# A change to a kernel

A Trainium2 kernel in raw Bass. Each change is traced through the code before it is run; then its result is given, and at the end why.

## The inputs

From the reference program:

~~~python
kernel_name = 'mk_conv_seq_d4_conv_nhwc256_r2_e030a0'
~~~

The reference program's inputs, by name, type and shape:

~~~text
x: float32 [4, 64, 128, 128]
L0_conv_w1: float32 [16, 64]
L0_conv_bn1_gamma: float32 [16]
L0_conv_bn1_beta: float32 [16]
L0_conv_bn1_mean: float32 [16]
L0_conv_bn1_var: float32 [16]
L0_conv_x_min: float32 [16, 4]
L0_conv_x_max: float32 [16, 4]
L0_conv_y_min: float32 [16, 4]
L0_conv_y_max: float32 [16, 4]
L0_conv_bn2_gamma: float32 [64]
L0_conv_bn2_beta: float32 [64]
L0_conv_bn2_mean: float32 [64]
L0_conv_bn2_var: float32 [64]
L1_conv_ln1_w: float32 [4, 64]
L1_conv_ln1_b: float32 [4, 64]
L1_conv_ln2_w: float32 [4, 64]
L1_conv_ln2_b: float32 [4, 64]
L1_conv_w1: float32 [4, 2, 64, 64]
L1_conv_w2: float32 [4, 2, 64, 64]
L1_conv_b1: float32 [4, 2, 64]
L1_conv_b2: float32 [4, 2, 64]
L1_conv_mlp_w1: float32 [4, 64, 256]
L1_conv_mlp_b1: float32 [4, 256]
L1_conv_mlp_w2: float32 [4, 256, 64]
L1_conv_mlp_b2: float32 [4, 64]
L2_conv_w1: float32 [16, 64]
L2_conv_bn1_gamma: float32 [16]
L2_conv_bn1_beta: float32 [16]
L2_conv_bn1_mean: float32 [16]
L2_conv_bn1_var: float32 [16]
L2_conv_x_min: float32 [16, 4]
L2_conv_x_max: float32 [16, 4]
L2_conv_y_min: float32 [16, 4]
L2_conv_y_max: float32 [16, 4]
L2_conv_bn2_gamma: float32 [64]
L2_conv_bn2_beta: float32 [64]
L2_conv_bn2_mean: float32 [64]
L2_conv_bn2_var: float32 [64]
L3_conv_w1: float32 [16, 64]
L3_conv_bn1_gamma: float32 [16]
L3_conv_bn1_beta: float32 [16]
L3_conv_bn1_mean: float32 [16]
L3_conv_bn1_var: float32 [16]
L3_conv_x_min: float32 [16, 4]
L3_conv_x_max: float32 [16, 4]
L3_conv_y_min: float32 [16, 4]
L3_conv_y_max: float32 [16, 4]
L3_conv_bn2_gamma: float32 [64]
L3_conv_bn2_beta: float32 [64]
L3_conv_bn2_mean: float32 [64]
L3_conv_bn2_var: float32 [64]
~~~

## The kernel

This version passes the check below. Parts that the changes do not touch are left out, as marked.

~~~python
from contextlib import ExitStack
import numpy as np
import concourse.bass as bass
from concourse import mybir
F32 = mybir.dt.float32
F16 = mybir.dt.float16
I32 = mybir.dt.int32
ALU = mybir.AluOpType
ACT = mybir.ActivationFunctionType
AX = mybir.AxisListType
P = 128
B, C = 4, 64
NB = 4
K = C // NB
HALF = P // 2
L = 4
HID = 256
HC = HID // P
KW = P // 2 + 1
THR = 0.01
BANK = 512
UNITS = 4 * B
RING = 8
U_ROWS = HALF // 4
U_CHUNKS = U_ROWS * P // BANK
# ... lines 26 to 32 left out
def constants():
# ... lines 34 to 41 left out
    kh = row_frequencies()
    out[DFT_H] = out[DFT_H][:, kh]
    quarter = HALF // 2
    even, odd, low, mid = kh[:HALF], kh[HALF:], n[:quarter], np.arange(P - quarter + 1, P + 1)
    out[DFT_HI][:HALF, 0:HALF] = np.hstack([np.sin(turn[even][:, mid % P]), np.cos(turn[even][:, low])])
    out[DFT_HI][:HALF, quarter - 1] = np.cos(turn[even, quarter])
    out[DFT_HI][HALF:, 0:HALF] = np.hstack([np.cos(turn[odd][:, low]), np.sin(turn[odd][:, mid % P])])
    out[DFT_HI][HALF:, HALF - 1] = np.sin(turn[odd, P - quarter])
# ... lines 50 to 58 left out
    mirror = mirror[kh][:, kh]
# ... lines 60 to 75 left out
def box_layer(nc, layer, const, w, turns, src, dst, zd, s_par, s_z_out):
    tag = f"box{layer}"
    par_before, z_before = 16 * layer * N_PAR, layer * 16 * UNITS // 4
    with ExitStack() as ctx:
        def sb(name, shape):
            return ctx.enter_context(nc.sbuf_tensor(f"{tag}_{name}", shape, F32))
        def psum(name):
            return ctx.enter_context(nc.psum_tensor(f"{tag}_{name}", [P, BANK], F32))
        def sem(name):
            return ctx.enter_context(nc.semaphore(f"{tag}_{name}"))
        banks = [psum(f"bank{i}") for i in range(8)]
# ... lines 87 to 97 left out
        zs = sb("zs", [P, 4, BANK])
# ... lines 99 to 139 left out
        with nc.Block() as block:
            @block.sync
            def _(sp):
# ... lines 143 to 148 left out
                def load_x(k, u):
                    for b in range(B):
                        sp.dma_start(x[:, u, b], src["pcq"](b)[:, bass.ds(k * NB, NB), :]).then_inc(s_x_ld[u], 16)
# ... lines 152 to 168 left out
                def group(i):
                    for l in range(steps(i)):
# ... lines 171 to 176 left out
                        sp.dma_start(dst(b)[:, bass.ds((i * 3 + u) * NB, NB), :], o[:, l % 4]).then_inc(s_out[l % 4], 16)
# ... lines 178 to 181 left out
            def _(pool):
# ... lines 183 to 190 left out
                def store_unit(t):
                    b, part = divmod(t, UNITS // B)
                    pool.wait_ge((s_z_dve, s_z_act)[t % 2], t // 2 + 1)
                    to = zd[b].rearrange("k (t j r) q -> t j k (r q)", t=UNITS // B, j=2 * U_CHUNKS)[part]
                    pool.dma_start(to, zs[:, t % 4, :]).then_inc(s_z_out[t % 4], 16)
                def make_raw(i, u):
                    if not is_first_group(i):
                        pool.wait_ge(s_taps, i * 3 + u - 2)
                    for axis in range(2):
                        e = edges[:, axis, :, bass.ds((i * 3 + u) * NB, NB)]
# ... lines 201 to 219 left out
            def _(dve):
                n = [0]
                V = nc.vector
                def make_taps(i, u, part):
# ... lines 224 to 228 left out
                    elif part == 1:
# ... lines 230 to 232 left out
                        V.tensor_copy(affine_k[:, u], affine[:, :, bass.ds(k * NB, NB)])
# ... lines 234 to 344 left out
            def _(pe):
# ... lines 346 to 351 left out
                for t in range(UNITS):
# ... lines 353 to 355 left out
                    for j in range(U_CHUNKS):
                        mm = nc.tensor.matmul(banks[z_banks[t % 4]][j * 2 * K:(j + 1) * 2 * K, :], w1bd[:],
                                              xc[:, t % RING, j * BANK:(j + 1) * BANK], start=True, stop=True)
                    mm.then_inc(s_z_mm, 1)
# ... lines 360 to 372 left out
                def second(i, l):
# ... lines 374 to 383 left out
                    for j in range(NB):
                        h, t = half1[:, l % 2, j, :], taps[:, u, 1, j, :]
                        mm = nc.tensor.matmul(banks[2 + l % 3][:, j * P:(j + 1) * P], t if turns else h,
                                              h if turns else t, start=True, stop=True)
                    mm.then_inc(s_f2, 1)
# ... lines 389 to 400 left out
def box_rows(nc, layer, const, w, src, dst, zd, table, kept, s_early, s_early_par, s_last, s_par, s_z_out):
# ... lines 402 to 404 left out
    with ExitStack() as ctx:
        def sb(name, shape):
            return ctx.enter_context(nc.sbuf_tensor(f"{tag}_{name}", shape, F32))
        def psum(name):
            return ctx.enter_context(nc.psum_tensor(f"{tag}_{name}", [P, BANK], F32))
        def sem(name):
            return ctx.enter_context(nc.semaphore(f"{tag}_{name}"))
        banks = [psum(f"bank{i}") for i in range(8)]
# ... lines 413 to 426 left out
        work = sb("work", [P, 16, BANK])
# ... lines 428 to 447 left out
        with nc.Block() as block:
            @block.sync
            def _(sp):
# ... lines 451 to 458 left out
                def load_taps(k):
                    for a in range(2):
                        first = table[a * C + k * NB:a * C + (k + 1) * NB, :]
                        stretch = bass.AP(first.tensor, first.offset, [[1, P], [2 * P, NB], [1, P]])
# ... lines 463 to 483 left out
            def _(pool):
# ... lines 485 to 492 left out
                def store_unit(t):
                    b, g = divmod(t, UNITS // B)
                    pool.wait_ge((s_z_dve, s_z_act)[t % 2], t // 2 + 1)
                    to = zd[b].rearrange("(g r j) k q -> g (j k) r q", g=UNITS // B, j=8)[g]
                    pool.dma_start(to, four(zs[:, t % 4])).then_inc(s_z_out[t % 4], 16)
# ... lines 498 to 628 left out
            def _(pe):
                for t in range(UNITS + 1):
# ... lines 631 to 634 left out
                    if t < UNITS:
# ... lines 636 to 640 left out
                        for j in range(4):
                            if t >= 1:
                                pe.wait_ge((s_rows_act, s_rows_dve)[j % 2], 2 * t - 1 + j // 2)
                            for r in range(4):
                                h = P - 2 - 32 * g - 8 * r - 2 * j
                                mm = nc.tensor.transpose(banks[turn_banks[j]][:, r * P:(r + 1) * P],
                                                         x[:, b, h:h + 2].rearrange("p h c -> p (h c)"), ident[:])
                            mm.then_inc(s_turn, 1)
                    u = t - 1
                    if u >= 0:
# ... lines 651 to 656 left out
                        for j in range(4):
                            mm = nc.tensor.matmul(banks[z_banks[u % 2]][j * 2 * K:(j + 1) * 2 * K, :], w1bd[:],
                                                  rows[:, u % 2, j], start=True, stop=True)
                        mm.then_inc(s_z_mm, 1)
# ... lines 661 to 696 left out
HB = 8
BLOCKS = P // HB
SH = 2 * HB
LOADS = 4
INVERSES = HALF // HB
SETS = 4
RUNS = B * L
# ... lines 704 to 713 left out
def fresh_count(n):
    return sum(fresh(m) for m in range(-2, n) if m + 2 < RUNS)
# ... lines 716 to 719 left out
FORWARD_SLOT, SPECTRUM_SLOT, BACKWARD_SLOT = 19, 23, 44
# ... lines 721 to 723 left out
def parts_before(slot):
# ... lines 725 to 728 left out
    if slot <= BACKWARD_SLOT:
        return min(U_SPECTRUM + slot - SPECTRUM_SLOT, U_BACKWARD)
    if slot <= NEXT_SLOTS[0]:
        return U_BACKWARD + 2 * (slot - BACKWARD_SLOT)
# ... lines 733 to 747 left out
def has_second(number):
    return 0 <= number < SETS * RUNS
def has_first(number):
    return 0 <= number < SETS * RUNS
FIRST_ROOT, END_ROOT = -7, SETS * RUNS - 1
# ... lines 753 to 791 left out
        ins = V.scalar_tensor_tensor(out=r, in0=total, scalar=1.5 * CUBIC, in1=r, op0=ALU.add, op1=ALU.mult)
    n[0] += 1
    return ins.then_inc(step, 1)
def afno_layers(nc, const, w, src, dst, kept, early, s_early, s_early_par, s_last):
    with ExitStack() as ctx:
        def sb(name, shape, dtype=F32):
            return ctx.enter_context(nc.sbuf_tensor(f"a_{name}", shape, dtype))
        def sem(name):
            s = ctx.enter_context(nc.semaphore(f"a_{name}"))
            sems.append(s)
            return s
        def psum(name, cols=BANK):
            return ctx.enter_context(nc.psum_tensor(f"a_{name}", [P, cols], F32))
        sems = []
        wide = psum("wide", 2 * BANK)
        turned, result = psum("turned"), psum("result")
        pair = [ctx.enter_context(nc.psum_tensor(f"a_pair{i}", [P, 2 * BANK], F32)) for i in range(2)]
        bank = [pair[i // 2][:, i % 2 * BANK:(i % 2 + 1) * BANK] for i in range(4)]
        images = kept["images"]
        x = images[:, B - 1].rearrange("p (h c) -> p h c", c=C)
        y = [images[:, i].rearrange("p (c q) -> p c q", q=P) for i in range(2)]
        taken = [0]
        def third(cols):
            a = taken[0]
            taken[0] += cols
            assert taken[0] <= P * C
            return images[:, 2, a:a + cols]
        g = sb("g", [P, KW, 2, C])
        iy = g[:].rearrange("p k r c -> p (k r) c")
        hidden = third(2 * HC * 2 * BANK).rearrange("p (r j q) -> p r j q", r=2, j=HC)
        delta = third(BANK)
        y2, yc = (third(2 * BANK).rearrange("p (r q) -> p r q", r=2) for _ in range(2))
        sq = sb("sq", [P, SH, C])
        odd = sb("odd", [P, HB, C])
        upper = sb("upper", [P, C, SH])
        stage = sb("stage", [P, 2, SH, C])
        xf = sb("xf", [P, BANK])
        o1 = sb("o1", [P, BANK])
        o2 = sb("o2", [P, 3, 4, 2, C])
        mag = sb("mag", [P, 2, 4, 2, C])
        ends = sb("ends", [P, 2, 2, C])
        stat = sb("stat", [P, 4, SETS, 2, 2 * SH])
        ident = kept["ident"]
        dft_w = kept["dft_w"]
        dft_h, dft_hi, idft_e, idft_o, sym_e, sym_o = (
            sb(n, [P, P]) for n in ("dft_h", "dft_hi", "idft_e", "idft_o", "sym_e", "sym_o"))
        mix1_fold, mix2 = sb("mix1_fold", [P, L, P]), sb("mix2", [P, L, P])
        mix1_b, mix1_b0 = sb("mix1_b", [P, L]), sb("mix1_b0", [P, L])
        mix2_b = sb("mix2_b", [P, L, 2 * C])
        up_fold, up_b, up_b2 = third(L * HID).rearrange("p (l q) -> p l q", l=L), sb("up_b", [P, L, HC]), sb("up_b2", [P, L, HC])
        down, down_b = third(L * HC * C).rearrange("p (l j c) -> p l j c", l=L, j=HC), sb("down_b", [P, L])
        ln1, ln2 = sb("ln1", [P, L, 2]), sb("ln2", [P, L, 2])
        room = hidden[:].rearrange("p r j q -> p (r j q)")
        mix1, mix1_s = (room[:, i * L * P:(i + 1) * L * P].rearrange("p (l q) -> p l q", l=L) for i in range(2))
        up, up_s = (room[:, (2 + 2 * i) * L * P:(4 + 2 * i) * L * P].rearrange("p (l q) -> p l q", l=L) for i in range(2))
        centre = room[:, 6 * L * P:6 * L * P + P]
        s_const, s_wscaled, s_wfold, s_wready = (sem(n) for n in ("const", "wscaled", "wfold", "wready"))
        s_w = sem("w")
        s_raw = [sem(f"raw{i}") for i in range(2)]
        s_spill, s_reload = [sem(f"spill{i}") for i in range(8)], [sem(f"reload{i}") for i in range(8)]
        s_stage_out = [sem(f"stage_out{i}") for i in range(2)]
        s_stage = sem("stage")
        s_step, s_act_step = sem("step"), sem("act_step")
        s_sq, s_sq_read, s_root, s_y, s_fold = (sem(n) for n in ("sq", "sq_read", "root", "y", "fold"))
        s_zero, s_fw, s_g_dve, s_g_act = (sem(n) for n in ("zero", "fw", "g_dve", "g_act"))
        s_fh, s_xf, s_mix1, s_o1, s_mix2, s_o2 = (sem(n) for n in ("fh", "xf", "mix1", "o1", "mix2", "o2"))
        s_top, s_masked, s_sym, s_ends = (sem(n) for n in ("top", "masked", "sym", "ends"))
        s_ih, s_first_half, s_iy = sem("ih"), sem("first_half"), sem("iy")
        s_iw, s_odd, s_even, s_x, s_x_up = (sem(n) for n in ("iw", "odd", "even", "x", "x_up"))
        s_y2, s_tr, s_yc, s_up, s_hid, s_down, s_delta, s_back, s_res = (
            sem(n) for n in ("y2", "tr", "yc", "up", "hid", "down", "delta", "back", "res"))
        def four(a):
            return a.rearrange("p (a b) -> p a b", a=4)
        def rows(a):
            return a.rearrange("p (h c) -> p h c", c=C)
        def squares_of(r, kind, u):
            return mag[:].rearrange("p t k r c -> p (t k r) c") if in_mag(r, kind, u) else sq[:]
        def o1_of(j):
            return odd[:].rearrange("p h c -> p (h c)") if j % 2 else o1[:]
        def first_half_of(i):
# ... lines 872 to 879 stand in the diff
            return 16 * (n + 1) * len(strip_pieces(k, u))
        def staged(k, u, n):
            i = stored_count(n)
            return 16 * (SETS * i + k + 1 + (i + 1 if u else 0))
        def strip_of(n, k, u):
            row = strip_row(k, u)
            return stage[:, u] if fresh(n) and n > -2 else x[:, row:row + SH]
        def copy_spectrum(i, copy, negate, eng, step, count):
            ps, cs = four(bank[i % 4]), slice(4 * i, 4 * i + 4)
            re, im = ps[:, :, 0:KW].rearrange("p c k -> p k c"), ps[:, :, KW:P].rearrange("p c k -> p k c")
            copy(g[HALF:P, 1:KW - 1, 0, cs], im[HALF:P])
            chain(eng, step, count, negate(g[HALF:P, :, 1, cs], re[HALF:P]))
            copy(g[0:HALF + 1, :, 0, cs], re[0:HALF + 1])
            return copy(g[0:HALF + 1, 1:KW - 1, 1, cs], im[0:HALF + 1])
        def periods():
            for n in range(-2, RUNS + 1):
                for q in range(BLOCKS if n < RUNS else 2):
                    yield n, q
        def parts(n, q, s, inverse, forward, spectrum, backward):
            for u in parts_in(q, s):
                if u < U_FORWARD:
                    if 0 <= n < RUNS:
                        inverse(n, INVERSES // 2 + u)
                elif 0 <= n + 1 < RUNS:
                    if u < U_SPECTRUM:
                        forward(n + 1, u - U_FORWARD)
                    elif u < U_BACKWARD:
                        spectrum(n + 1, u - U_SPECTRUM)
                    elif u < U_NEXT:
                        backward(n + 1, u - U_BACKWARD)
                    else:
                        inverse(n + 1, u - U_NEXT)
        with nc.Block() as block:
            @block.sync
            def _(sp):
                def load_raw(n):
                    if n >= 0:
                        sp.wait_ge(s_iw, INVERSES * n + 1)
                    for i in range(LOADS):
                        cs = slice(i * C // LOADS, (i + 1) * C // LOADS)
                        sp.dma_start(y[n % 2][:, cs, :], src[image_of(n + 2)][:, cs, :]).then_inc(s_raw[n % 2], 16)
                def spill(n, k, u):
                    row = strip_row(k, u)
                    sp.wait_ge(s_res, BLOCKS * n + 4 * k + 2 * u + 2)
                    for a, h, m in strip_pieces(k, u):
                        sem = s_last if (n, k, u) == (RUNS - 1, SETS - 1, 1) else s_spill[2 * k + u]
                        sp.dma_start(dst[image_of(n)][:, h:h + m], x[:, row + a:row + a + m]).then_inc(sem, 16)
                def store_stage(n, k, u):
                    sp.wait_ge(s_stage, 2 * (SETS * fresh_count(n) + k) + u + 1)
                    for a, h, m in strip_pieces(k, u):
                        sp.dma_start(dst[image_of(n + 2)][:, h:h + m], stage[:, u, a:a + m]).then_inc(s_stage_out[u], 16)
                def reload(n, k, u):
                    row = strip_row(k, u)
                    sp.wait_ge(s_spill[2 * k + u], spilled(k, u, n - 1))
                    if not fresh(n - 1) and has_first(SETS * (n + 1) + k):
                        sp.wait_ge(s_y, 2 * (SETS * (n + 1) + k) + u + 1)
                    if layer_of(n) == 0:
                        sp.wait_ge(s_stage_out[u], staged(k, u, n - 2))
                    for a, h, m in strip_pieces(k, u):
                        sp.dma_start(x[:, row + a:row + a + m], dst[image_of(n)][:, h:h + m]
                                     ).then_inc(s_reload[2 * k + u], 16)
                load_raw(-2)
                for t, i in ((ident, IDENT), (dft_w, DFT_W), (dft_h, DFT_H), (dft_hi, DFT_HI), (idft_e, IDFT_E),
                             (idft_o, IDFT_O), (sym_e, SYM_E), (sym_o, SYM_O)):
                    sp.dma_start(t[:], const[i]).then_inc(s_const, 16)
                load_raw(-1)
                for n, q in periods():
                    if (n, q) == (RUNS - 1, 4):
                        sp.wait_ge(s_iw, INVERSES * n + 1)
                        with nc.allow_non_contiguous_dma("small parameters"):
                            for to, what in early:
                                sp.dma_start(to, what).then_inc(s_early_par, 16)
                        for i in range(2):
                            sp.dma_start(images[:, i], dst[i].rearrange("w h c -> w (h c)")).then_inc(s_early[i], 16)
                    if q == 0 and n >= 0 and n + 2 < RUNS and fresh(n):
                        load_raw(n)
                    if q % 4 == 3 and 0 <= n < RUNS:
                        spill(n, q // 4, 0)
                    if q % 4 == 3 and -1 <= n and n + 2 < RUNS and fresh(n):
                        store_stage(n, q // 4, 0)
                    if q % 4 == 3:
                        m, k = (n, q // 4 - 1) if q >= 4 else (n - 1, SETS - 1)
                        if 1 <= m + 1 < RUNS:
                            for u in range(2):
                                reload(m + 1, k, u)
                    if q % 4 == 0:
                        m, k = (n, q // 4 - 1) if q else (n - 1, SETS - 1)
                        if -1 <= m and m + 2 < RUNS and fresh(m):
                            store_stage(m, k, 1)
                    if q % 4 == 1:
                        m, k = (n, q // 4 - 1) if q > 1 else (n - 1, SETS - 1)
                        if 0 <= m < RUNS:
                            spill(m, k, 1)
                for k in range(SETS):
                    for u in range(2):
                        if (k, u) != (SETS - 1, 1):
                            sp.wait_ge(s_spill[2 * k + u], spilled(k, u, RUNS - 1))
            @block.gpsimd
            def _(pool):
                G = nc.gpsimd
                with nc.allow_non_contiguous_dma("small weights"):
# ... lines 981 to 994 left out
                    for j in range(HC):
# ... lines 996 to 1015 left out
                def normalise(i):
# ... lines 1017 to 1020 left out
                    row, r = block_row(i % BLOCKS), (i // 4 - 1) % SETS
# ... lines 1022 to 1024 left out
                def next_y(n, k, u):
# ... lines 1026 to 1032 left out
                    to = upper[:] if u else y[n % 2][:, :, SH * k:SH * k + SH]
                    G.tensor_tensor(to, strip_of(n, k, u).rearrange("p h c -> p c h"), std.broadcast_to([P, C, SH]),
# ... lines 1035 to 1051 left out
                def masked(n, j):
# ... lines 1053 to 1057 left out
                    if j > 0:
                        for r in range(2):
                            to = slice(r * HALF + kw + lo, r * HALF + kw + 4)
                            ins = G.tensor_tensor(y[n % 2][:, :, to].rearrange("p c k -> p k c"), o2[:, j % 3, lo:4, r],
                                                  mask[:, lo:4], ALU.mult)
                    ins.then_inc(s_masked, 1)
                for n, q in periods():
                    Q = BLOCKS * n + q
                    m, k = (n, q // 4 - 1) if q >= 4 else (n - 1, SETS - 1)
                    comes = -2 <= m and m + 2 < RUNS
                    for s in range(4):
                        parts(n, q, s, inverse, other, spectrum, other)
                        if s == 0 and 0 <= Q + 2 < BLOCKS * RUNS:
# ... lines 1071 to 1079 left out
                        if q < 2 and s == 1 and -2 <= n - 1 and n + 1 < RUNS:
                            fold(n - 1, SETS - 2, q)
            @block.vector
            def _(dve):
# ... lines 1084 to 1094 left out
                def fold_weights():
                    for l in range(L):
                        dve.wait_ge(s_wfold, l + 1)
                        V.tensor_copy(mix1_fold[:, l], bank[l][:, 0:P])
                        V.tensor_copy(up_fold[:, l], bank[l][:, P:P + HID])
                        V.scalar_tensor_tensor(out=mix1_b0[:, l:l + 1], in0=bank[l][:, P + HID:P + HID + 1], scalar=float(P),
                                               in1=mix1_b[:, l:l + 1], op0=ALU.mult, op1=ALU.add)
                        V.tensor_tensor(up_b2[:, l], bank[l][:, P + HID + 1:P + HID + 1 + HC], up_b[:, l], ALU.add
                                        ).then_inc(s_wready, 1)
                def inverse(n, j):
                    ev, od = rows(bank[2 * (j % 2)]), rows(bank[2 * (j % 2) + 1])
# ... lines 1106 to 1130 left out
                def spectrum(n, t):
# ... lines 1132 to 1137 left out
                    if 0 <= j < N_CHUNK:
# ... lines 1139 to 1142 left out
                        V.tensor_tensor(o2[:, j % 3, 0:k].rearrange("p k r c -> p k (r c)"), four(bank[3])[:, 0:k],
                                        mix2_b[:, layer_of(n), None, :].broadcast_to([P, k, P]), ALU.add
                                        ).then_inc(s_o2, 1)
                    if t == 10:
                        dve.wait_ge(s_sym, n + 1)
                        V.tensor_copy(m1[:, :, 0:KW:KW - 1].rearrange("p c k -> p k c"),
                                      bank[1][:, 0:2 * C].rearrange("p (k c) -> p k c", k=2)).then_inc(s_ends, 1)
# ... lines 1150 to 1162 left out
                def backward(n, i):
                    quarter = HALF // 2
# ... lines 1165 to 1167 left out
                    V.tensor_tensor(iy_rows(i, 0, [P - quarter + 1, 2], [1, quarter]), first, second[:, ::-1], ALU.add)
                    V.tensor_tensor(iy_rows(i, HALF, [-1, quarter]), first[:, 0], second[:, 1], ALU.subtract)
                    V.tensor_tensor(iy_rows(i, P - quarter - 1, [-1, quarter - 1]), first[:, 1, 0:quarter - 1],
                                    second[:, 0, 0:quarter - 1], ALU.subtract).then_inc(s_iy, 1)
                def residual(i):
                    row = block_row(i % BLOCKS)
                    dve.wait_ge(s_back, i + 1)
                    V.tensor_tensor(x[:, row:row + HB], rows(result), x[:, row:row + HB], ALU.add).then_inc(s_res, 1)
                def sum_up(r, kind, u, part):
# ... lines 1177 to 1184 left out
                    to = stat[:, part, r % SETS, kind - 1, u * SH:(u + 1) * SH]
                    if part == 0:
# ... lines 1187 to 1190 left out
                        else:
                            dve.wait_ge(s_res, BLOCKS * n + 4 * k + 2 * u + 2)
                        V.tensor_reduce(to, strip, AX.X, ALU.add)
                    else:
                        dve.wait_ge(s_sq, squares_before(r, kind, u) + 1)
                        V.tensor_reduce(to, squares_of(r, kind, u), AX.X, ALU.add).then_inc(s_sq_read, 1)
# ... lines 1197 to 1209 left out
                for n, q in periods():
                    Q, r = BLOCKS * n + q, SETS * n + q // 4
# ... lines 1212 to 1216 left out
                    if q in CLOSED and 0 <= Q - 2 < BLOCKS * RUNS:
# ... lines 1218 to 1221 left out
                        for strip in strips:
                            sum_up(*strip, 0)
                    parts(n, q, 0, inverse, forward, spectrum, backward)
                    if q == 14:
                        for strip in strips_at(n, 13)[:1]:
                            sum_up(*strip, 1)
                    if q not in CLOSED and 0 <= Q - 2 < BLOCKS * RUNS:
                        residual(Q - 2)
                    if q == 2 and FIRST_ROOT <= SETS * n < END_ROOT:
                        root(SETS * n, range(ROOT_STEPS // 2, ROOT_STEPS))
                    if q == 13:
                        for strip in strips_at(n, 12)[1:]:
                            sum_up(*strip, 0)
                    if q == 14 and rooted:
                        root(r, range(ROOT_STEPS))
                    if q == 15:
                        for strip in strips_at(n, 14)[:1]:
                            sum_up(*strip, 1)
                    late = (2 if q in CLOSED else 3) if q == 5 or q % 4 == 3 and fresh(n) else 1
                    for s in range(1, 4):
                        parts(n, q, s, inverse, forward, spectrum, backward)
                        if q == 13 and s == 1:
                            for strip in strips_at(n, 12)[1:]:
                                sum_up(*strip, 1)
                        if s == late and not around:
                            for strip in strips:
                                sum_up(*strip, 0)
                                if q not in CLOSED and q not in (13, 14):
                                    sum_up(*strip, 1)
                        if s == (3 if around else late + 1) and q in CLOSED:
                            for strip in strips:
                                sum_up(*strip, 1)
                        if rooted:
                            if (q, s) in ((1, 3), (5, 3), (9, 2)):
                                root(r, range(ROOT_STEPS // 2))
                            if (q, s) in ((6, 1), (9, 3)):
                                root(r, range(ROOT_STEPS // 2, ROOT_STEPS))
            @block.scalar
            def _(act):
                A = nc.scalar.activation
                count = [0]
                def inverse(n, j):
                    act.wait_ge(s_iw, INVERSES * n + j + 1)
                    act.wait_ge(s_x_up, INVERSES * n + j)
                    if j == 0:
                        act.wait_ge(s_mix2, N_CHUNK * (n + 1) - 1)
                    A(odd[:].rearrange("p h c -> p (h c)"), bank[2 * (j % 2) + 1][:], ACT.Copy).then_inc(s_odd, 1)
                def forward(n, i):
                    if i % 2 == 1:
                        if i == 1:
                            act.wait_ge(s_zero, 2 * n + 1)
                        act.wait_ge(s_fw, GROUPS * n + i + 1)
                        copy_spectrum(i, lambda o, a: A(o, a, ACT.Copy), lambda o, a: A(o, a, ACT.Copy, scale=-1.0),
                                      act, s_act_step, count).then_inc(s_g_act, 1)
                def spectrum(n, t):
                    before, l = N_CHUNK * n, layer_of(n)
                    j = t - 1
                    if 0 <= j < N_CHUNK:
                        cols = chunk(j) * P
                        if j == 0:
                            act.wait_ge(s_wready, l + 1)
                        act.wait_ge(s_mix1, before + j + 1)
                        if before + j >= 2:
                            act.wait_ge(s_mix2, before + j - 1)
                        if j == 1 and n:
                            act.wait_ge(s_x_up, INVERSES * n)
                        first = 0
                        if j == 1:
                            A(o1_of(j)[:, 0:1], bank[2][:, 0:1], ACT.Relu, bias=mix1_b0[:, l:l + 1])
                            first = 1
                        A(o1_of(j)[:, first:cols], bank[2][:, first:cols], ACT.Relu, bias=mix1_b[:, l:l + 1]
                          ).then_inc(s_o1, 1)
                    if t < N_CHUNK:
                        cols = chunk(t) * P
                        act.wait_ge(s_fh, before + t + 1)
                        if t >= 1:
                            act.wait_ge(s_mix1, before + t)
                        A(xf[:, 0:cols], bank[0][:, 0:cols], ACT.Copy).then_inc(s_xf, 1)
                def backward(n, i):
                    quarter = HALF // 2
# ... lines 1302 to 1308 stand in the diff
                    l = layer_of(i // BLOCKS)
                    act.wait_ge(s_up, HC * i + j + 1)
                    if j == 0 and i >= 2:
                        act.wait_ge(s_down, i - 1)
                    A(hidden[:, i % 2, j], wide[:], ACT.Gelu, bias=up_b2[:, l, j:j + 1]).then_inc(s_hid, 1)
                def operand(i):
                    act.wait_ge(s_tr, i + 1)
                    if i >= 2:
                        act.wait_ge(s_up, HC * (i - 1))
                    A(yc[:, i % 2], turned[:], ACT.Copy).then_inc(s_yc, 1)
                def mlp_delta(i):
                    l = layer_of(i // BLOCKS)
                    act.wait_ge(s_down, i + 1)
                    if i >= 1:
                        act.wait_ge(s_back, i)
                    A(delta[:], result[:], ACT.Identity, bias=down_b[:, l:l + 1]).then_inc(s_delta, 1)
                def square(r, kind, u):
                    if kind == 1:
                        n, k = divmod(r + 1, SETS)
                        act.wait_ge(s_x_up if u or k == 1 else s_x, INVERSES * n + 2 * k + 2)
                        row = strip_row(k, u)
                        strip = x[:, row:row + SH]
                    else:
                        n, k = divmod(r + 7, SETS)
                        n -= 2
                        if fresh(n):
                            act.wait_ge(s_stage, 2 * (SETS * fresh_count(n) + k) + u + 1)
                        else:
                            act.wait_ge(s_res, BLOCKS * n + 4 * k + 2 * u + 2)
                        strip = strip_of(n, k, u)
                    i = squares_before(r, kind, u)
                    if in_mag(r, kind, u):
                        act.wait_ge(s_masked, N_CHUNK * (n + 1))
                    elif i:
                        act.wait_ge(s_sq_read, i - ((kind, u) == (2, 1) and in_mag(r, 1, 1) and has_second(r + 1)))
                    A(squares_of(r, kind, u), strip, ACT.Square).then_inc(s_sq, 1)
                def fill_stage(n, k, u):
                    number = SETS * (n + 2) + k
                    if k == 0:
                        act.wait_ge(s_raw[n % 2], 16 * LOADS * (fresh_count(n) // 2 + 1))
                    if n > -2:
                        act.wait_ge(s_y, 2 * number - 2 + u + 1)
                        if stored_count(n) or k:
                            act.wait_ge(s_stage_out[u], staged(k - 1, u, n) if k else 16 * (SETS + u) * stored_count(n))
                    for a, h, m in strip_pieces(k, u):
                        ins = A(strip_of(n, k, u)[:, a:a + m], y[n % 2][:, :, h:h + m].rearrange("p c h -> p h c"), ACT.Copy)
                    ins.then_inc(s_stage, 1)
                for n, q in periods():
                    Q = BLOCKS * n + q
                    if 0 <= Q < BLOCKS * RUNS:
                        gelu(Q, 0)
                    if q in CLOSED and 0 <= Q + 1 < BLOCKS * RUNS:
                        operand(Q + 1)
                    parts(n, q, 0, inverse, forward, spectrum, backward)
                    if q not in CLOSED and 0 <= Q + 1 < BLOCKS * RUNS:
                        operand(Q + 1)
                    if q not in (12, 14, 15) and not (q % 4 == 3 and fresh(n)):
                        for strip in strips_at(n, q):
                            square(*strip)
                    parts(n, q, 1, inverse, forward, spectrum, backward)
                    if q not in CLOSED and q != 4 and 0 <= Q < BLOCKS * RUNS:
                        gelu(Q, 1)
                    if q in (12, 14) or q == 15 and not fresh(n):
                        for strip in strips_at(n, q)[:1]:
                            square(*strip)
                    if q % 4 == 3 and fresh(n):
                        if n + 2 < RUNS:
                            fill_stage(n, q // 4, 0)
                        for strip in strips_at(n, q):
                            square(*strip)
                    parts(n, q, 2, inverse, forward, spectrum, backward)
                    if q == 4 and 0 <= Q < BLOCKS * RUNS:
                        gelu(Q, 1)
                    if q not in CLOSED and 0 <= Q - 1 < BLOCKS * RUNS:
                        mlp_delta(Q - 1)
                    parts(n, q, 3, inverse, forward, spectrum, backward)
                    if q in CLOSED and 0 <= Q < BLOCKS * RUNS:
                        gelu(Q, 1)
                    if q == 12:
                        for strip in strips_at(n, q)[1:]:
                            square(*strip)
                    if q in CLOSED and 0 <= Q - 1 < BLOCKS * RUNS:
                        mlp_delta(Q - 1)
                    if q % 4 == 0:
                        m, k = (n, q // 4 - 1) if q else (n - 1, SETS - 1)
                        if -2 <= m and m + 2 < RUNS and fresh(m):
                            fill_stage(m, k, 1)
            @block.tensor
            def _(pe):
                M = nc.tensor.matmul
                pe.wait_ge(s_const, 16 * 8)
                for l in range(L):
                    pe.wait_ge(s_wscaled, 2 * l + 2)
                    M(bank[l][:, 0:P], centre, mix1_s[:, l], start=True, stop=True)
                    M(bank[l][:, P:P + HID], centre, up_s[:, l], start=True, stop=True)
                    M(bank[l][:, P + HID:P + HID + 1], mix1[0:C, l], ln1[0:C, l, 1:2], start=True, stop=True)
                    for j in range(HC):
                        mm = M(bank[l][:, P + HID + 1 + j:P + HID + 2 + j], up[0:C, l, j * P:(j + 1) * P], ln2[0:C, l, 1:2],
                               start=True, stop=True)
                    mm.then_inc(s_wfold, 1)
                def inverse(n, j):
                    if j == 0:
                        pe.wait_ge(s_iy, C // 8 * (n + 1))
                    elif j >= 2:
                        pe.wait_ge(s_x, INVERSES * n + j - 1)
                        pe.wait_ge(s_odd, INVERSES * n + j - 1)
                    ev, od = bank[2 * (j % 2)], bank[2 * (j % 2) + 1]
                    low = P - HB - HB * j + 1
                    M(ev[:], idft_e[:], iy[:, HB * j:HB * j + HB], start=True, stop=True)
                    if j == 0:
                        M(od[:, (HB - 1) * C:], idft_e[:], iy[:, HALF:HALF + 1], start=True, stop=True)
                    high = min(low + HB, P)
                    M(od[:, 0:(high - low) * C], idft_o[:], iy[:, low:high], start=True, stop=True).then_inc(s_iw, 1)
                def forward(n, i):
                    if i == 0:
                        pe.wait_ge(s_fold, SETS * (n + 1))
                        if n:
                            pe.wait_ge(s_x, INVERSES * n - 1)
                        else:
                            pe.wait_ge(s_wready, L)
                    if i == 2 and n:
                        pe.wait_ge(s_x, INVERSES * n)
                    if i >= 4:
                        pe.wait_ge((s_g_dve, s_g_act)[i % 2], GROUPS // 2 * n + i // 2 - 1)
                    for c in range(4):
                        mm = M(bank[i % 4][:, c * P:(c + 1) * P], y[n % 2][:, 4 * i + c, :], dft_w[:], start=True, stop=True)
                    mm.then_inc(s_fw, 1)
                def spectrum(n, t):
                    before, l = N_CHUNK * n, layer_of(n)
                    def first_mix(j):
                        pe.wait_ge(s_xf, before + j + 1)
                        if j >= 1:
                            pe.wait_ge(s_o1, before + j)
                        cols = chunk(j) * P
                        M(bank[2][:, 0:cols], mix1_fold[:, l], xf[:, 0:cols], start=True, stop=True).then_inc(s_mix1, 1)
                    def second_mix(j):
                        pe.wait_ge(s_o1, before + j + 1)
                        if j >= 1:
                            pe.wait_ge(s_o2, before + j)
                        for k in range(chunk(j)):
                            mm = M(bank[3][:, k * P:(k + 1) * P], o1_of(j)[:, k * P:(k + 1) * P], mix2[:, l],
                                   start=True, stop=True)
                        mm.then_inc(s_mix2, 1)
                    if t == N_CHUNK:
                        second_mix(t - 2)
                    if 0 <= t - 1 < N_CHUNK:
                        first_mix(t - 1)
                    if t < N_CHUNK:
                        if t == 0:
                            pe.wait_ge(s_g_dve, GROUPS // 2 * (n + 1))
                            pe.wait_ge(s_g_act, GROUPS // 2 * (n + 1))
                            pe.wait_ge(s_zero, 2 * n + 2)
                        else:
                            pe.wait_ge(s_xf, before + t)
                        for k in range(chunk(t)):
                            mm = M(bank[0][:, k * P:(k + 1) * P], g[:, first_kw(t) + k].rearrange("p r c -> p (r c)"),
                                   dft_h[:], start=True, stop=True)
                        mm.then_inc(s_fh, 1)
                    if t >= 2 and t != N_CHUNK:
                        second_mix(t - 2)
                    if t == 8:
                        pe.wait_ge(s_masked, before + 2)
                        M(bank[1][:, 0:2 * C], sym_e[:], ends[:, :, 0, :], start=True, stop=False)
                        M(bank[1][:, 0:2 * C], sym_o[:], ends[:, :, 1, :], start=False, stop=True).then_inc(s_sym, 1)
                def backward(n, i):
# ... lines 1474 to 1487 stand in the diff
                    l = layer_of(i // BLOCKS)
# ... lines 1489 to 1494 stand in the diff
                               start=True, stop=True)
                    mm.then_inc(s_up, 1)
                def mlp_down(i):
                    l = layer_of(i // BLOCKS)
                    pe.wait_ge(s_hid, HC * (i + 1))
                    if i:
                        pe.wait_ge(s_res, i)
                    for j in range(HC):
                        for half in range(2):
                            mm = M(result[half * C:(half + 1) * C, :], down[:, l, j, :],
                                   hidden[:, i % 2, j, half * BANK:(half + 1) * BANK], start=j == 0, stop=j == HC - 1)
                    mm.then_inc(s_down, 1)
                def turn(i):
                    pe.wait_ge(s_y2, i + 1)
                    if i:
                        pe.wait_ge(s_yc, i)
                    for h in range(HB // 2):
                        mm = nc.tensor.transpose(turned[:, h * P:(h + 1) * P], y2[:, i % 2, h * P:(h + 1) * P], ident[:])
                    mm.then_inc(s_tr, 1)
                def turn_back(i):
                    pe.wait_ge(s_delta, i + 1)
                    for k in range(HB // 2):
                        mm = nc.tensor.transpose(result[:, k * P:(k + 1) * P], delta[:, k * P:(k + 1) * P], ident[:])
                    mm.then_inc(s_back, 1)
                def turns(Q):
                    if 0 <= Q - 2 < BLOCKS * RUNS:
                        turn_back(Q - 2)
                    if 0 <= Q + 1 < BLOCKS * RUNS:
                        turn(Q + 1)
                for n, q in periods():
                    Q = BLOCKS * n + q
                    turns_first = q in CLOSED or q == BACKWARD_SLOT // 4
                    if turns_first:
                        turns(Q)
                    parts(n, q, 0, inverse, forward, spectrum, backward)
                    if not turns_first:
                        turns(Q)
                    for s in range(1, 4):
                        parts(n, q, s, inverse, forward, spectrum, backward)
                        if s == (3 if q in CLOSED else 2 if q == 4 else 1) and 0 <= Q < BLOCKS * RUNS:
                            mlp_up(Q, 1)
                        if s == (3 if q in CLOSED else 2) and 0 <= Q - 1 < BLOCKS * RUNS:
                            mlp_down(Q - 1)
                    if 0 <= Q + 1 < BLOCKS * RUNS:
                        mlp_up(Q + 1, 0)
        clear(nc, sems)
        nc.all_engine_barrier()
LAYER_INPUTS = {
    "L0_conv": ["w1", "bn1_gamma", "bn1_beta", "bn1_mean", "bn1_var", "x_min", "x_max", "y_min", "y_max",
                "bn2_gamma", "bn2_beta", "bn2_mean", "bn2_var"],
    "L1_conv": ["ln1_w", "ln1_b", "ln2_w", "ln2_b", "w1", "w2", "b1", "b2", "mlp_w1", "mlp_b1", "mlp_w2", "mlp_b2"],
}
LAYER_INPUTS["L2_conv"] = LAYER_INPUTS["L3_conv"] = LAYER_INPUTS["L0_conv"]
def build(nc, ins, out):
    const = ins["constants"]
    part = {t: {n: ins[f"{t}_{n}"] for n in names} for t, names in LAYER_INPUTS.items()}
    def scratch(name, shape):
        return nc.dram_tensor(name, shape, F32, kind="Internal").ap()
    turned, planes = scratch("turned", [B, P, C, P]), scratch("planes", [B, C, P, P])
    rows = scratch("rows", [B, P, P, C])
    z = [scratch(f"z{i}", [B, P, K, P] if i == 1 else [B, K, P, P]) for i in range(3)]
    table = scratch("table", [P, 2 * P])
    x = ins["x"]
    def edges(w, p, q):
        return w | {"p_max": w[p + "_max"], "p_min": w[p + "_min"], "q_max": w[q + "_max"], "q_min": w[q + "_min"]}
    def channels_first(t):
        return {"pcq": lambda b: t[b].rearrange("c p q -> p c q"),
                "halves": lambda b: t[b].rearrange("c (s p) q -> (c s) (p q)", s=2)}
    with nc.semaphore("par") as s_par, ExitStack() as ctx:
        s_z_out = [ctx.enter_context(nc.semaphore(f"z_out{i}")) for i in range(4)]
        s_early = [ctx.enter_context(nc.semaphore(f"early{i}")) for i in range(2)]
        s_early_par, s_last = (ctx.enter_context(nc.semaphore(n)) for n in ("early_par", "last"))
        box_layer(nc, 0, const, edges(part["L0_conv"], "x", "y"), True,
                  channels_first(x), lambda b: turned[b], z[0], s_par, s_z_out)
        with nc.sbuf_tensor("images", [P, B, P * C], F32) as images, nc.sbuf_tensor("ident", [P, P], F32) as ident, \
                nc.sbuf_tensor("dft_w", [P, P], F32) as dft_w:
            w1, bn1c = dft_w[0:2 * K, 0:C], dft_w[:, C:C + 4]
            kept = {"images": images, "ident": ident, "dft_w": dft_w, "w1": w1, "bn1c": bn1c}
            part2 = part["L2_conv"]
            early = [(w1[h * K:(h + 1) * K, :], part2["w1"]) for h in range(2)]
# ... lines 1575 to 1595 left out
~~~

## The check

Each version is built for the chip and then run in the instruction-level simulator with its race detector on. The run must end, and the outputs must be finite and agree with the reference within bounds. A version can fail by a data race, a semaphore race, a deadlock, NaN or inf, wrong values, a read of memory that it has not written, or a refusal by the build. The simulator fills memory that was never written with NaN and refuses most reads of bytes that still belong to an earlier tile. The race detector takes semaphore waits and drains, with what follows from them, as order. Queue order serves between TensorE's matmuls and transposes, except in the row-tile case below; on another engine it does not order a compute instruction's write after an earlier compute instruction's read, whatever the distance. It also counts as data races, when nothing orders them, two engines on one PSUM bank and 32-partition quadrant, reads included; two matmuls from different row tiles of one tiling mode into one bank and quadrant; and two Pool instructions in which different Q7 cores both read or both write the same 16 partitions, the cores being counted from each operand's start partition. A wait on an engine's compute instruction covers its earlier compute instructions. Most reads of SBUF or PSUM bytes last written under another tensor's name are refused, padding included.

## Change 1, to the kernel above

~~~diff
--- before.py
+++ after.py
@@ -872,8 +872,10 @@
             return (o1 if i % 2 else xf)[:].rearrange("p (t h c) -> p t h c", t=2, c=8)
         def iy_rows(i, start, *steps):
             return bass.AP(iy.tensor, start * C + 8 * i, [[2 * KW * C, P], *([step * C, count] for step, count in steps), [1, 8]])
+        def pair_of(i):
+            return (pair[0], pair[1], wide)[i % 3]
         def of_kh(i):
-            return pair[i % 2][:].rearrange("p (k t h c) -> p k t h c", k=2, c=8, t=2)
+            return pair_of(i)[:].rearrange("p (k t h c) -> p k t h c", k=2, c=8, t=2)
         def mask_of(j):
             return mag[:, j % 3 // 2, :, j % 3 % 2]
         def spilled(k, u, n):
@@ -1302,7 +1304,7 @@
                     act.wait_ge(s_ih, C // 8 * n + i + 1)
                     if i >= 2:
                         act.wait_ge(s_iy, C // 8 * n + i - 1)
-                    ends_of_kh = bass.AP(pair[i % 2], (quarter - 1) * 8, [[2 * BANK, P], [BANK + quarter * 8, 2], [1, 8]])
+                    ends_of_kh = bass.AP(pair_of(i), (quarter - 1) * 8, [[2 * BANK, P], [BANK + quarter * 8, 2], [1, 8]])
                     A(iy_rows(i, quarter, [HALF, 2]), ends_of_kh, ACT.Copy)
                     A(first_half_of(i), of_kh(i)[:, :, 1], ACT.Copy).then_inc(s_first_half, 1)
                 def gelu(i, j):
@@ -1474,14 +1476,16 @@
                     if i == 0:
                         pe.wait_ge(s_masked, N_CHUNK * (n + 1))
                         pe.wait_ge(s_ends, n + 1)
-                    if i >= 2:
-                        pe.wait_ge(s_iy, C // 8 * n + i - 1)
+                    if i == 2:
+                        pe.wait_ge(s_hid, HC * (BLOCKS * n + BACKWARD_SLOT // 4) + 1)
+                    if i >= 3:
+                        pe.wait_ge(s_iy, C // 8 * n + i - 2)
                     for c in range(8):
                         for part in range(2):
                             to = slice(part * HALF, (part + 1) * HALF)
                             for odd_kh in range(2):
                                 kh = slice(odd_kh * HALF, (odd_kh + 1) * HALF)
-                                mm = M(bank[2 * (i % 2) + odd_kh][to].rearrange("p (h c) -> p c h", c=8)[:, c], y[n % 2][kh, 8 * i + c, to],
+                                mm = M(pair_of(i)[to, odd_kh * BANK:(odd_kh + 1) * BANK].rearrange("p (h c) -> p c h", c=8)[:, c], y[n % 2][kh, 8 * i + c, to],
                                        dft_hi[kh, 0:HALF], start=True, stop=True)
                     mm.then_inc(s_ih, 1)
                 def mlp_up(i, j):
@@ -1489,6 +1493,8 @@
                     pe.wait_ge(s_yc, i + 1)
                     if i or j:
                         pe.wait_ge(s_hid, HC * i + j)
+                    if j and i % BLOCKS == BACKWARD_SLOT // 4:
+                        pe.wait_ge(s_iy, C // 8 * (i // BLOCKS) + 6)
                     for half in range(2):
                         cs = slice(half * C, (half + 1) * C)
                         mm = M(wide[:, half * BANK:(half + 1) * BANK], up_fold[cs, l, j * P:(j + 1) * P], yc[cs, i % 2],
~~~

### Trace

1. The hunks in order.
 - Hunk 1 adds `pair_of(i)`, a choice of `pair[0]`, `pair[1]`, `wide` by `i % 3`, and points `of_kh` at it.
 - Hunk 2 points the scalar engine's `ends_of_kh` at `pair_of(i)`.
 - Hunk 3 changes the TensorE `backward`. The `s_iy` wait for `i >= 2` becomes an `s_hid` wait at `i == 2` and a looser `s_iy` wait for `i >= 3`. The matmul output becomes a slice of `pair_of(i)`.
 - Hunk 4 adds an `s_iy` wait to `mlp_up` for `j == 1` in the block where `i % BLOCKS == BACKWARD_SLOT // 4`.

2. Constants. `HB = 8` and P = 128 give BLOCKS = 16. HC = 256 // 128 = 2. `C // 8` = 8 units per run. RUNS = 4 * 4 = 16. `BACKWARD_SLOT` = 44, so `BACKWARD_SLOT // 4` = 11. The units map as 0, 3, 6 to `pair[0]`; 1, 4, 7 to `pair[1]`; 2 and 5 to `wide`.

3. Are the new operands legal? `wide = psum("wide", 2 * BANK)` has shape [128, 1024] fp32, the same shape as each `pair[i]`, so two banks. `[to, odd_kh * BANK:(odd_kh + 1) * BANK]` is 64 partitions by 512 columns inside one bank. `rearrange("p (h c) -> p c h", c=8)[:, c]` leaves 64 columns at a step of 8, which matches `dft_hi[kh, 0:HALF]` with 64 columns. For pairs 0 and 1, `bank[2 * (i % 2) + odd_kh]` named the same bytes for the same remainder. `bass.AP(pair_of(i), (quarter - 1) * 8, [[2 * BANK, P], ...])` keeps its row pitch of 1024. No build refusal shows here, and no space is added.

4. Which run and which period does `backward` belong to? `parts(n, q, s, ...)` calls `backward(n + 1, u - U_BACKWARD)` under `0 <= n + 1 < RUNS`. The run argument is thus one above the period number. `parts_before` gives `U_BACKWARD` at slot 44 and adds two units per slot, so if `parts_in` covers the difference, units 0 and 1 fall at q = 11, s = 0, and units 2 and 3 at s = 1. The body of `parts_in` is left out, but the `n + 1` does not depend on it. The first call with a legal run is in period n = -1, as `backward(0, i)`.

5. Reuse of `pair[0]` at unit 3, run 0: the wait is `s_iy >= 8 * 0 + 3 - 2` = 1, so unit 0 has been consumed. Unit 4 waits for 2, which covers unit 1. Unit 7 waits for 5, which covers unit 4. The three-deep rotation is consistent with the looser count.

6. The new wait at unit 2: `pe.wait_ge(s_hid, HC * (BLOCKS * n + BACKWARD_SLOT // 4) + 1)`. The name `n` here is the parameter of `backward`, the run. For run 0 the value is 2 * (0 + 11) + 1 = 23. Who raises `s_hid`? The printed increment is in `gelu`: `A(hidden[:, i % 2, j], wide[:], ACT.Gelu, ...).then_inc(s_hid, 1)`, two per block. The 23rd increment is `gelu(11, 0)`.

7. When does `gelu(11, 0)` run? On the scalar engine, `if 0 <= Q < BLOCKS * RUNS: gelu(Q, 0)` with Q = BLOCKS * n + q, n being the period. Q = 11 is period 0, q = 11. In period -1, q = 11 gives Q = -5, so no gelu is issued there. When TensorE reaches `backward(0, 2)`, `s_hid` is 0.

8. Could the scalar engine run ahead and deliver the 23 increments? `gelu(i, j)` first does `act.wait_ge(s_up, HC * i + j + 1)`, and `s_up` is raised by `mlp_up` on TensorE. The first is `mlp_up(0, 0)`, called as `mlp_up(Q + 1, 0)` when Q + 1 = 0, that is at the end of period -1, q = 15. TensorE runs its program in order, and `backward(0, 2)` stands before that call. So `s_up` stays at 0, `gelu(0, 0)` never starts, and `s_hid` stays at 0. The wait for 23 sits in front of the instruction that it depends on.

9. Might a different slot assignment save it? `backward(0, ...)` would have to come after `mlp_up(11, 0)`, which lies in period 0, but `parts` issues run 0's backward only from period -1. `inverse(0, 0)` also waits for `s_iy >= C // 8 * (n + 1)` = 8, so run 0's blocks cannot exist before its backward is complete. The cycle is closed on every schedule.

10. A middle run for comparison: period 4, q = 11, calls `backward(5, 2)` and waits for 2 * (80 + 11) + 1 = 183, while the gelu just before it in that period is block 75, value 151. The shift is one whole run, 32 counts, so this is no quirk of the first trip.

11. The mate in `mlp_up`: `pe.wait_ge(s_iy, C // 8 * (i // BLOCKS) + 6)`. For i = 11 this is 6. Run 0's backward has already brought `s_iy` to 8, while the backward beside this block is run 1, whose unit 5 gives 14. The wait is met early and does not protect `wide` from being overwritten while the backward readers of run 1 still use it. A possible PSUM race follows, but only in period 0, after the point where TensorE has stopped.

12. Unit 5 and `wide`: its wait is `s_iy >= 8 * n + 3`, which says nothing about `gelu(Q, 1)`. Whether `mlp_up(Q, 1)` lies before or after unit 5 turns on whether 11 is in `CLOSED`, which is left out. This too lies beyond the stop.

13. Weighing: the certain fault met first is TensorE at `backward(0, 2)` in period -1, waiting for `s_hid` 23 while all later `s_up` increments stand behind it. The stale `s_iy` threshold is a second fault that execution should not reach. Before the stop, units 0 and 1 use the old pairs with the old order, so no earlier race appears. The forecast is a deadlock.

Verdict before the run: it deadlocks (chance of passing: 3 in 100).

### Result

The version deadlocked.

~~~text
DeadlockException: Deadlock detected!
simulate(): machine quiescent with 40 timeline(s) still parked — deadlock:
  Core 0: ACT waits for PE, PE waits for ACT.
  The program has branches, so an instruction said to be still to come may never run.
  Core 0: ACT is stuck at I-13368 (EventSemaphore, just before kernel.py:1308): a_ih (Sem203) is 2 and must be >= 3. PE I-20583 (Matmult, kernel.py:1488) would add 1, but comes 31 instructions 
~~~

## Trying a fix

Trace step 6 found the stopping wait: run 0 asks `s_hid` for 23, so `PE` parks before unit 2 and ACT finds `a_ih` at 2, needing 3. The message is cut after "31 instructions". Hunk 3 took the run for the period; block and run are one period apart. The same slip sits in `mlp_up`, whose run is `i // BLOCKS + 1`, absent in the last period. Its count is wrong too: `turns_first` names slot 44's quarter beside `CLOSED`, so 11 is likely outside it and `mlp_up(Q, 1)` stands between units 3 and 4. It needs unit 2 read, count 3; 6 would wait for a unit behind it. Unit 5 then needs `gelu(Q, 1)`, and `mlp_up(Q + 1, 0)` needs unit 5 read.

~~~diff
--- before.py
+++ after.py
@@ -1477,6 +1477,6 @@
                         pe.wait_ge(s_masked, N_CHUNK * (n + 1))
                         pe.wait_ge(s_ends, n + 1)
-                    if i == 2:
-                        pe.wait_ge(s_hid, HC * (BLOCKS * n + BACKWARD_SLOT // 4) + 1)
+                    if n and i % 3 == 2:
+                        pe.wait_ge(s_hid, HC * (BLOCKS * (n - 1) + BACKWARD_SLOT // 4) + 1 + i // 3)
                     if i >= 3:
                         pe.wait_ge(s_iy, C // 8 * n + i - 2)
@@ -1494,6 +1494,6 @@
                     if i or j:
                         pe.wait_ge(s_hid, HC * i + j)
-                    if j and i % BLOCKS == BACKWARD_SLOT // 4:
-                        pe.wait_ge(s_iy, C // 8 * (i // BLOCKS) + 6)
+                    if i // BLOCKS + 1 < RUNS and (i % BLOCKS, j) in ((BACKWARD_SLOT // 4, 1), (BACKWARD_SLOT // 4 + 1, 0)):
+                        pe.wait_ge(s_iy, C // 8 * (i // BLOCKS + 1) + (3 if j else 6))
                     for half in range(2):
                         cs = slice(half * C, (half + 1) * C)
~~~

Run 0 skips the `s_hid` wait, since nothing has used `wide` before it. Later runs alternate on `wide`: `gelu(Q, 0)`, unit 2, `mlp_up(Q, 1)`, `gelu(Q, 1)`, unit 5, `mlp_up(Q + 1, 0)`, each handover now with a wait on work already ahead of it in every queue. The last period is exempt. The main risk is the left-out `CLOSED` and `parts_in`: were 11 closed, unit 5 would wait for a gelu behind it. The left-out vector lines must also read through `of_kh`. Chance of passing: 84 in 100.

The patched version deadlocked.

~~~text
DeadlockException: Deadlock detected!
simulate(): machine quiescent with 5 timeline(s) still parked — deadlock:
  Core 0: PE waits for ACT, ACT waits for PE.
  The program has branches, so an instruction said to be still to come may never run.
  Core 0: PE is stuck at I-21535 (EventSemaphore, just before kernel.py:1488): a_hid (Sem215) is 23 and must be >= 24. ACT I-13785 (Activation, kernel.py:1315) would add 1, but comes 9 instructions after I-13773, where ACT is stuck; 488 more instructions would add to it.
  Core 0: ACT is stuck at I-13773 (EventSemaphore, just before kernel.py:1308): a_ih (Sem203) is 13 and must be >= 14. PE I-21567 (Matmult, kernel.py:1488) would add 1, but comes 32 instructions after I-21535, where PE is stuck; 114 more instructions would add to it.
[cut]
~~~

### A second try, on top of the first

The first patch mended the run offset: run 0 passes, and `a_hid` 23 lets run 1 start unit 2. Its guess about `CLOSED` was wrong and set this cycle. `a_ih` 13 is 8 + 5, so units 0 to 4 of run 1 are issued; `PE` stands before unit 5, asking 2 * 11 + 2 = 24 of `a_hid`. ACT waits for unit 5's count, 14, and the increment to 24 is `gelu(11, 1)`, which comes 9 instructions later, behind units 5, 6 and 7. So 11 is in `CLOSED`, and `mlp_up(Q, 1)` follows unit 7. Unit 5 needs no gelu count: its `s_iy` wait covers unit 2, the last user of `wide`. `mlp_up(Q, 1)` must instead wait for unit 5's readers, count 6 of the right run; `mlp_up(Q + 1, 0)`, later in the queue, inherits that.

~~~diff
--- before.py
+++ after.py
@@ -1477,6 +1477,6 @@
                         pe.wait_ge(s_masked, N_CHUNK * (n + 1))
                         pe.wait_ge(s_ends, n + 1)
-                    if n and i % 3 == 2:
-                        pe.wait_ge(s_hid, HC * (BLOCKS * (n - 1) + BACKWARD_SLOT // 4) + 1 + i // 3)
+                    if n and i == 2:
+                        pe.wait_ge(s_hid, HC * (BLOCKS * (n - 1) + BACKWARD_SLOT // 4) + 1)
                     if i >= 3:
                         pe.wait_ge(s_iy, C // 8 * n + i - 2)
@@ -1494,6 +1494,6 @@
                     if i or j:
                         pe.wait_ge(s_hid, HC * i + j)
-                    if i // BLOCKS + 1 < RUNS and (i % BLOCKS, j) in ((BACKWARD_SLOT // 4, 1), (BACKWARD_SLOT // 4 + 1, 0)):
-                        pe.wait_ge(s_iy, C // 8 * (i // BLOCKS + 1) + (3 if j else 6))
+                    if j and i // BLOCKS + 1 < RUNS and i % BLOCKS == BACKWARD_SLOT // 4:
+                        pe.wait_ge(s_iy, C // 8 * (i // BLOCKS + 1) + 6)
                     for half in range(2):
                         cs = slice(half * C, (half + 1) * C)
~~~

The order on `wide` becomes `gelu(Q, 0)`, units 2 and 5, then `mlp_up(Q, 1)`, with a wait at each handover. Unit 5's readers stand ahead of `gelu(Q, 1)` on the scalar engine and wait for nothing that this matmul feeds, so the cycle opens. The last period stays exempt, as it has no run 16. What remains is a left-out vector line that might name a pair without `of_kh`, or an unseen user of `wide`; both look unlikely. Chance of passing: 92 in 100.

The patched version passed the check.

The pass confirms the period offset at unit 2 and that 11 is in `CLOSED`, which the first try guessed wrongly from `turns_first`. Its "Its count is wrong too" is false: 6 was right, only the run was one too low. The patch cures the deadlock, keeps the three-way rotation and gives up no part of it. No run tested the `mlp_up` wait alone, so its need rests on the code; the patched version was not run on a chip.

## Why change 1 failed

The deciding rule comes from the code: an in-order engine must not wait for an increment that depends on its own later instruction. Before the change, `backward` on TensorE used only the two pairs. It waited on `s_masked` and `s_ends` at unit 0 and on `s_iy` from unit 2 on, and had no wait on `s_hid`, which `gelu` raises.

The second fault, the stale `s_iy` count in `mlp_up`, follows another rule: a wait for a count that an earlier run's units already reach does not order the units of a later run. It has to name the run whose units share the buffer in that period.

On a chip the unpatched version would hang too; the Trainium skill's page on debugging hangs names unsatisfiable semaphore waits as a cause.

The trace in hindsight. Steps 6 to 8 decided it: 23 wanted, 0 reachable. Step 11 says the possible race follows "only in period 0"; its stale threshold recurs in periods 0 to 14, where 6 is asked while run 1's unit 5 gives 14, and so on. No run showed that race. The patched version asks for the right run and leaves out the last period, beside which no backward exists. Steps 4 and 12 rest on left-out lines. The second deadlock answers step 12: `gelu(11, 1)` stood behind units 5 to 7 on the scalar engine, so 11 is in `CLOSED`, and `mlp_up(Q, 1)` comes after unit 5, as hunk 4's count of 6 supposed.

To carry over. When a wait is added between two pipelined stages, work out its threshold for the first and the last period using each function's own index, since here `backward` counts runs one ahead of the blocks that `gelu` handles. Then check that the increment does not depend on a later instruction of the waiting engine, and settle where both calls stand in the period before choosing the count.
